# A change to a kernel

A Trainium2 kernel in Tile. Each change is traced through the code before it is run; then its result is given, and at the end why.

## The inputs

From the reference program:

~~~python
kernel_name = 'mk_conv_attn_hybrid_d4_conv_nhwc128_9c205d'
~~~

The reference program's inputs, by name, type and shape:

~~~text
x: float32 [8, 56, 56, 128]
L0_conv_w_in: float32 [128, 128]
L0_conv_b_in: float32 [128]
L0_conv_dw_w: float32 [128, 1, 3, 3]
L0_conv_dw_b: float32 [128]
L0_conv_bn_g: float32 [128]
L0_conv_bn_b: float32 [128]
L0_conv_bn_m: float32 [128]
L0_conv_bn_v: float32 [128]
L0_conv_w_off: float32 [128, 72]
L0_conv_b_off: float32 [72]
L0_conv_w_msk: float32 [128, 36]
L0_conv_b_msk: float32 [36]
L0_conv_w_out: float32 [128, 128]
L0_conv_b_out: float32 [128]
L0_conv_ln1_g: float32 [128]
L0_conv_ln1_b: float32 [128]
L0_conv_w_fc1: float32 [128, 512]
L0_conv_b_fc1: float32 [512]
L0_conv_w_fc2: float32 [512, 128]
L0_conv_b_fc2: float32 [128]
L0_conv_ln2_g: float32 [128]
L0_conv_ln2_b: float32 [128]
L0_conv_gamma1: float32 [128]
L0_conv_gamma2: float32 [128]
L2_attn_W_k: float32 [128, 128]
L2_attn_W_q: float32 [128, 128]
L2_attn_W_v: float32 [128, 128]
L2_attn_W_o: float32 [128, 128]
L2_ffn_gate_w: float32 [64, 128]
L2_ffn_gate_b: float32 [64]
L2_ffn_weight1: float32 [64, 129, 512]
L2_ffn_weight2: float32 [64, 513, 128]
L3_attn_w_in: float32 [384, 128]
L3_attn_w_out: float32 [128, 128]
L3_attn_b_out: float32 [128]
L3_attn_ln_w: float32 [128]
L3_ffn_gate_w: float32 [64, 128]
L3_ffn_gate_b: float32 [64]
L3_ffn_weight1: float32 [64, 129, 512]
L3_ffn_weight2: float32 [64, 513, 128]
~~~

## The kernel

This version passes the check below. Parts that the changes do not touch are left out, as marked.

~~~python
from contextlib import ExitStack
import concourse.bass as bass
import concourse.tile as tile
from concourse import mybir
from concourse._compat import with_exitstack
from concourse.masks import make_identity
F32 = mybir.dt.float32
I32 = mybir.dt.int32
U32 = mybir.dt.uint32
AF = mybir.ActivationFunctionType
ALU = mybir.AluOpType
AX = mybir.AxisListType
PSUM = bass.MemoryType.PSUM
DRAM = bass.MemoryType.DRAM
NB, IH, IW, C = 8, 56, 56, 128
S = IH * IW
T = 112
NT = S // T
GT = 4
NG = NT // GT
QC = GT * T
KT = -(-S // 128)
PW = IW + 2
GRP, NP, CG = 4, 9, 32
GP = GRP * NP
NPOS = (PW - 2) * PW + PW - 1
PT = -(-NPOS // 128)
XPAD = PT * 128 + PW + 2
VW = IW + 4
PH, PX, NX = 7, 4, 14
SW = PX + 4
KP = (PH + 4) * SW
R4 = 4 * C
WB, WCOLS, WSTEP, WITER, WEPS = 64, NB * S * C // 64, 9, 5, 0.01
WHALF = WCOLS // 2
HD, DK = 8, 16
H3, D3 = 4, 32
E, HID, EG = 64, 512, 4
AHEAD = 4
# ... lines 40 to 45 stand in the diff
    pass
def make_consts(tc, pool):
    nc = tc.nc
    k = Consts()
    k.ident = pool.tile([128, 128], F32, name="ident")
    make_identity(nc, k.ident)
    k.eps = pool.tile([128, 1], F32, name="eps_col")
    nc.vector.memset(k.eps, EPS)
    k.mhalf = pool.tile([128, 32], F32, name="mhalf")
    nc.vector.memset(k.mhalf, -0.5)
    k.ones = pool.tile([1, 128], F32, name="ones_row")
    nc.vector.memset(k.ones, 1.0)
    k.expert = pool.tile([128, E], F32, name="expert")
    nc.vector.tensor_tensor(k.expert, k.ident[:, :E], k.ident[:, E:], ALU.add)
    return k
def row_bc(nc, pool, ap, parts, name):
    t = pool.tile([parts, ap.shape[-1]], F32, name=name)
    nc.sync.dma_start(t, ap.partition_broadcast(parts))
    return t
def col(nc, pool, ap, name):
    n = ap.shape[0] // 128
    t = pool.tile([128, n], F32, name=name)
    with nc.allow_non_contiguous_dma(reason="a small vector over the partitions"):
        nc.sync.dma_start(t, ap.rearrange("(n p) -> p n", p=128))
    return t
def norm_stats(nc, k, pool, x, n, tag):
    st = pool.tile([T, n, 6], F32, tag=tag + "st", name=tag + "st")
    mv = pool.tile([T, n, 2], F32, tag=tag + "mv", name=tag + "mv")
    rs = pool.tile([T, n], F32, tag=tag + "rs", name=tag + "rs")
    for i in range(n):
        nc.vector.bn_stats(st[:, i], x[:, i])
        nc.vector.bn_aggr(mv[:, i], st[:, i])
    nc.scalar.activation(rs, mv[:, :, 1], AF.Sqrt, bias=k.eps[:T])
    nc.vector.reciprocal(rs, rs)
    return mv, rs
def normalize(nc, out, x, mv, rs, i):
    nc.vector.tensor_scalar(
        out, x, mv[:, i, 0:1], rs[:, i : i + 1], ALU.subtract, ALU.mult
    )
def transpose_group(nc, k, ps, tag, dst, src, copy):
    p = ps.tile([128, GT, T], F32, tag=tag, name="p_tr")
    for i in range(GT):
        nc.tensor.transpose(p[:, i, :], src[:, i, :], k.ident[:T, :T])
    copy(dst, p.rearrange("p a b -> p (a b)"))
def conv_layer(tc, k, x, w, z):
    nc = tc.nc
    n_batch = x.shape[0]
    with ExitStack() as ctx:
        cp = ctx.enter_context(tc.tile_pool(name="l0c", bufs=1))
        dp = ctx.enter_context(tc.tile_pool(name="l0d", bufs=1, space=DRAM))
# ... lines 96 to 98 left out
        q.om = dp.tile([n_batch, T, NT, 3 * GP], F32, name="om_d")
        q.strips = dp.tile([n_batch, NX, VW, SW, C], F32, name="strips")
        q.tab = dp.tile([PT * 128 * GRP, 4 * CG], F32, name="tab")
# ... lines 102 to 125 left out
        with ExitStack() as pre:
            ip = pre.enter_context(tc.tile_pool(name="l0i", bufs=1))
            hp = pre.enter_context(tc.tile_pool(name="l0h", bufs=2))
# ... lines 129 to 153 left out
            rows = q.strips.rearrange("n k y s c -> (n k) y (s c)")
# ... lines 155 to 164 left out
            for i in range(2):
                xp = ip.tile([C, PW, PW], F32, name=f"xp{i}")
                nc.gpsimd.memset(xp, 0.0)
                images.append(xp)
            for n in range(n_batch):
# ... lines 170 to 173 left out
                xp = images[n % 2]
# ... lines 175 to 207 left out
                acc = hp.tile([C, IH, IW], F32, name="acc")
# ... lines 209 to 258 left out
        taken = nc.values_load(near[0:1, 0:1], min_val=0, max_val=1)
# ... lines 260 to 275 left out
def advance(gens, n=1):
    for g in list(gens[:n]):
        try:
            next(g)
        except StopIteration:
            gens.remove(g)
def sample_near(tc, k, q, n_batch):
    nc = tc.nc
    with ExitStack() as ctx:
        bp = ctx.enter_context(tc.tile_pool(name="snb", bufs=1))
        op = ctx.enter_context(tc.tile_pool(name="sno", bufs=1))
        xp = ctx.enter_context(tc.tile_pool(name="snx", bufs=3))
        hp = ctx.enter_context(tc.tile_pool(name="snh", bufs=1))
        rp = ctx.enter_context(tc.tile_pool(name="snr", bufs=2))
        wp = ctx.enter_context(tc.tile_pool(name="snw", bufs=2))
# ... lines 291 to 293 left out
        WS = KP * GRP + SW * GRP - (PX - 1) * GRP
# ... lines 295 to 301 left out
        def weights(n):
            nc.gpsimd.memset(windows[:, :, :, : 5 * GRP], 0.0)
            for r0 in range(0, PH, 2):
# ... lines 305 to 328 left out
                for p in range(NP):
                    i, j = p // 3, p % 3
                    pr = rp.tile([T, 2 * PX, 3, 3 * GRP], F32, name="pr")[:, : n_r * PX]
# ... lines 332 to 341 left out
        def turn(t):
            first = t * WS - (t // PX * SW + t % PX) * GRP
# ... lines 344 to 374 left out
        def finish(n, r, xt, zt):
            p = ps.tile([C, QC], F32, tag="m", name="p_y")
            nc.tensor.matmul(
                p,
                q.w_out,
                smp[:, r * GT : (r + 1) * GT].rearrange("p t a -> p (t a)"),
                start=True,
                stop=True,
            )
            yT = wp.tile([C, QC], F32, name="yT")
            nc.scalar.activation(yT, p, AF.Identity, bias=q.b_out)
            yield from mlp(tc, k, q, wp, ps, n, r, yT, xt, zt)
# ... lines 387 to 413 left out
    st = wp.tile([T, GT, 6], F32, name="st")
    mv = wp.tile([T, GT, 2], F32, name="mv")
    rs = wp.tile([T, GT], F32, name="rs")
# ... lines 417 to 477 left out
        bp = ctx.enter_context(tc.tile_pool(name="sab", bufs=1))
        wp = ctx.enter_context(tc.tile_pool(name="saw", bufs=1))
# ... lines 480 to 482 left out
        with tc.tile_pool(name="sac", bufs=1) as tp:
            corner_table(tc, k, q, x, n, tp, ps)
        with tc.tile_pool(name="saa", bufs=1) as tp:
# ... lines 486 to 526 left out
def corner_table(tc, k, q, x, n, bp, ps):
# ... lines 528 to 532 left out
    xp = bp.tile([C, XPAD], F32, name="xp")
# ... lines 534 to 552 left out
    for i in range(PT):
# ... lines 554 to 567 left out
        src = p.rearrange("p c (g d) -> p g c d", g=GRP)
# ... lines 569 to 579 left out
def corners(tc, q, n, bp, idx, wt):
# ... lines 581 to 589 left out
    py = bp.tile([T, 1], F32, name="py")
# ... lines 591 to 619 left out
    at = bp.tile([T, 2, NT, GP], F32, name="at")
# ... lines 621 to 632 left out
    low = bp.tile([T, 2, NT, GP], F32, name="low")
# ... lines 634 to 660 left out
def whiten_layer(tc, k, z, y):
    nc = tc.nc
    n_half = -(-WCOLS // WSTEP) // 2
    first = (0, -WHALF % WSTEP)
# ... lines 665 to 668 left out
    with ExitStack() as ctx:
        bp = ctx.enter_context(tc.tile_pool(name="l1b", bufs=1))
        wp = ctx.enter_context(tc.tile_pool(name="l1w", bufs=3))
# ... lines 672 to 686 left out
        for h in range(2):
            rows = slice(h * WB, (h + 1) * WB)
# ... lines 689 to 730 left out
        sq = bp.tile([WB, WB], F32, name="sq")
# ... lines 732 to 749 left out
        zm = k.ident[:WB, :WB]
        for _ in range(WITER):
# ... lines 752 to 765 left out
        both = bp.tile([2 * WB, 2 * WB], F32, name="both")
        nc.vector.memset(both, 0.0)
        nc.vector.tensor_copy(both[:WB, :WB], dm)
        p = ps2.tile([2 * WB, WB], F32, tag="ns", name="p_low")
        nc.tensor.matmul(p[WB:], k.ident[:WB, :WB], dm, start=True, stop=True)
        nc.vector.tensor_copy(both[WB:, WB:], p[WB:])
        for c in range(0, WHALF, WC):
            nc.vector.tensor_scalar(
                x[:, c : c + WC], x[:, c : c + WC], mean, None, ALU.subtract
            )
            o = wp.tile([2 * WB, WC], F32, name="o")
            for i in range(0, WC, 512):
                p = ps.tile([2 * WB, 512], F32, tag="m", name="p_o")
                nc.tensor.matmul(
                    p, both, x[:, c + i : c + i + 512], start=True, stop=True
# ... lines 781 to 783 left out
                else:
                    nc.scalar.copy(o[:, i : i + 512], p)
            for h in range(2):
                nc.sync.dma_start(
                    yf[:, h * WHALF + c : h * WHALF + c + WC],
                    o[h * WB : (h + 1) * WB],
                )
def load_tokens(nc, dst, src):
    nc.sync.dma_start(dst, src.rearrange("(t p) c -> p t c", p=T))
def norm_and_transpose(nc, k, pool, ps, tag, x, xn, xT):
    mv, rs = norm_stats(nc, k, pool, x, NT, "nt")
    for t in range(NT):
        normalize(nc, xn[:, t], x[:, t], mv, rs, t)
    for g in range(NG):
        transpose_group(
            nc,
            k,
            ps,
            tag,
            xT[:, g * QC : (g + 1) * QC],
            xn[:, g * GT : (g + 1) * GT],
            nc.scalar.copy if g % 2 else nc.vector.tensor_copy,
# ... lines 806 to 812 stand in the diff
        cp = ctx.enter_context(tc.tile_pool(name="akc", bufs=1))
        bp = ctx.enter_context(tc.tile_pool(name="akb", bufs=2))
        ps = ctx.enter_context(tc.tile_pool(name="akp", bufs=6, space=PSUM))
        vas = []
        for i in range(2):
            va = cp.tile([128, 2, KT, 4, 32], F32, name=f"va{i}")
            nc.gpsimd.memset(va, 0.0)
            nc.gpsimd.memset(va[:, :, : KT - 1, :, DK : DK + 1], 1.0)
            nc.gpsimd.memset(va[: S - 128 * (KT - 1), :, KT - 1, :, DK : DK + 1], 1.0)
            vas.append(va)
        tops = cp.tile([128, n_b], F32, name="tops")
        wk = w.wk.rearrange("p h d -> p (h d)")
        for n in range(n_b):
# ... lines 826 to 831 stand in the diff
                nc.vector.bn_stats(st[:, i], t_sb[:, i])
                nc.vector.bn_aggr(mv[:, i], st[:, i])
            rs = rsqrt(nc, k, bp, mv, NT)
            xT = bp.tile([C, S], F32, name="xT")
            for g in range(NG):
                xn = bp.tile([T, GT, C], F32, name="xn")
                for i in range(GT):
                    normalize(nc, xn[:, i], t_sb[:, g * GT + i], mv, rs, g * GT + i)
                transpose_group(
                    nc, k, ps, "m", xT[:, g * QC : (g + 1) * QC], xn, nc.scalar.copy
                )
            kT = bp.tile([128, 2, S], F32, name="kT", bufs=1)
            for g in range(2):
                for c in range(NG):
                    cols = slice(c * QC, (c + 1) * QC)
                    p = ps.tile([128, QC], F32, tag="m", name="p_h")
                    nc.tensor.matmul(
                        p, wk[:, g * 128 : (g + 1) * 128], xT[:, cols], start=True, stop=True
                    )
                    if c % 2:
                        nc.scalar.activation(
                            kT[:, g, cols], p, AF.Identity, bias=w.one16, scale=DK**-0.25
                        )
                    else:
                        nc.vector.tensor_scalar(
                            kT[:, g, cols], p, DK**-0.25, w.one16, ALU.mult, ALU.add
                        )
                nc.sync.dma_start(kT_out[n, g], kT[:, g])
            va = vas[n % 2]
            for t, m in key_tiles():
                p = ps.tile([128, 2, 4, DK], F32, tag="m", name="p_v")
                nc.tensor.matmul(
                    p[:m].rearrange("p g j d -> p (g j d)"),
                    xT[:, t * 128 : t * 128 + m],
# ... lines 866 to 869 left out
                if t % 2:
                    nc.scalar.copy(va[:m, :, t, :, :DK], p[:m])
                else:
                    nc.vector.tensor_copy(va[:m, :, t, :, :DK], p[:m])
            for g in range(2):
                nc.sync.dma_start(va_out[n, g], va[:, g].rearrange("p t j d -> p (t j d)"))
            sq = bp.tile([128, 2 * KT * 4, DK], F32, name="sq", bufs=1)
            v = va.rearrange("p g t j d -> p (g t j) d")[:, :, :DK]
            nc.gpsimd.tensor_tensor(sq, v, v, ALU.mult)
            top = bp.tile([128, 2 * KT * 4], F32, name="top")
            nc.vector.tensor_reduce(top, sq, AX.X, ALU.add)
            nc.vector.tensor_reduce(tops[:, n : n + 1], top, AX.X, ALU.max)
        col = cp.tile([128, 1], F32, name="top_c")
        nc.vector.tensor_reduce(col, tops, AX.X, ALU.max)
        p = ps.tile([1, 128], F32, tag="m", name="p_tc")
        nc.tensor.transpose(p, col, k.ident)
        one = cp.tile([1, 1], F32, name="top_1")
        nc.vector.tensor_reduce(one, p, AX.X, ALU.max)
        p = ps.tile([128, 1], F32, tag="m", name="p_low")
        nc.tensor.matmul(p, k.ones, one, start=True, stop=True)
        nc.vector.tensor_scalar(low, p, -(DK**-0.5), None, ALU.mult)
        nc.vector.tensor_scalar(small, low[:1], -SMALL, None, ALU.is_ge)
        nc.vector.tensor_scalar(low, low, 1.0, None, ALU.subtract)
        nc.vector.tensor_tensor(low, low, w.one16, ALU.mult)
def rsqrt(nc, k, pool, mv, n):
    m = mv.shape[0]
    rs = pool.tile([m, n], F32, name="rs")
# ... lines 897 to 1026 stand in the diff
    nc = tc.nc
    n_b = yv.shape[1]
    with tc.For_i(0, n_b) as n:
        with tc.tile_pool(name="tok1", bufs=1) as tp:
            t = tp.tile([T, NT, C], F32, name="t")
            for h in range(2):
                nc.sync.dma_start(t[h * IW : (h + 1) * IW], yv[h, n])
            with ExitStack() as ctx:
                bp = ctx.enter_context(tc.tile_pool(name="aab", bufs=1))
                wp = ctx.enter_context(tc.tile_pool(name="aaw", bufs=2))
                att = bp.tile([T, NT, C], F32, name="att")
                for g in range(2):
                    attention_any(tc, k, w, kT_in[n, g], va_in[n, g], att, g)
                psm = ctx.enter_context(tc.tile_pool(name="aam", bufs=2, space=PSUM))
                for g in range(NG):
                    tiles = slice(g * GT, (g + 1) * GT)
                    aT = wp.tile([C, QC], F32, name="aT")
                    transpose_group(nc, k, psm, "m", aT, att[:, tiles], nc.scalar.copy)
                    p = psm.tile([T, GT, C], F32, tag="m", name="p_o")
                    for i in range(GT):
                        nc.tensor.matmul(
                            p[:, i], aT[:, i * T : (i + 1) * T], w.wo, start=True, stop=True
                        )
                    nc.vector.tensor_tensor(t[:, tiles], t[:, tiles], p, ALU.add)
            nc.sync.dma_start(t_g[n].rearrange("(t p) c -> p t c", p=T), t)
    with ExitStack() as ctx:
        bp = ctx.enter_context(tc.tile_pool(name="arb", bufs=1))
        wp = ctx.enter_context(tc.tile_pool(name="arw", bufs=2))
        ps = ctx.enter_context(tc.tile_pool(name="arp", bufs=4, space=PSUM))
        for n in range(n_b):
            t = bp.tile([T, NT, C], F32, name="t")
            load_tokens(nc, t, t_g[n])
            nc.sync.dma_start(t_out[n].rearrange("(t p) c -> p t c", p=T), t)
            xT = bp.tile([C, S], F32, name="xT")
            norm_and_transpose(nc, k, wp, ps, "m", t, t, xT)
            pr = bp.tile([E, S], F32, name="pr")
            for c in range(NG):
                cols = slice(c * QC, (c + 1) * QC)
                p = ps.tile([E, QC], F32, tag="m", name="p_g")
                nc.tensor.matmul(p, gate_w, xT[:, cols], start=True, stop=True)
                nc.vector.tensor_scalar(pr[:, cols], p, gate_b, None, ALU.add)
            for _ in choose(nc, k, wp, ps, pr, t_out[n], routes[n], pooled[:, n]):
                pass
def divide(nc, k, wp, psm, av_sb, att, g, c):
    p = psm.tile([T, GT, 4, 32], F32, tag="m", name="p_av")
    for i in range(GT):
        nc.tensor.transpose(
            p[:, i].rearrange("p j d -> p (j d)"),
            av_sb[:, i * T : (i + 1) * T],
            k.ident,
        )
    r = wp.tile([T, GT, 4], F32, name="r")
    nc.vector.reciprocal(r, p[:, :, :, DK])
    nc.vector.tensor_tensor(
        att[:, c * GT : (c + 1) * GT, 64 * g : 64 * g + 64].rearrange(
            "p i (j d) -> p i j d", j=4
        ),
        p[:, :, :, :DK],
        r.unsqueeze(3).to_broadcast([T, GT, 4, DK]),
        ALU.mult,
    )
def attention_any(tc, k, w, kT_in, va_in, att, g):
    nc = tc.nc
    with ExitStack() as ctx:
        bp = ctx.enter_context(tc.tile_pool(name="anb", bufs=1))
        wp = ctx.enter_context(tc.tile_pool(name="anw", bufs=3))
        pss = ctx.enter_context(tc.tile_pool(name="ans", bufs=2, space=PSUM))
        psa = ctx.enter_context(tc.tile_pool(name="ana", bufs=2, space=PSUM))
        psm = ctx.enter_context(tc.tile_pool(name="anm", bufs=2, space=PSUM))
        kT = bp.tile([128, S], F32, name="kT")
        nc.sync.dma_start(kT, kT_in)
        va = bp.tile([128, KT, 4, 32], F32, name="va")
# ... lines 1099 to 1105 left out
        for t in range(NT):
            for j in range(4):
                rows = slice(32 * j, 32 * j + DK)
# ... lines 1109 to 1139 left out
        for c in range(NG):
            av = psa.tile([128, QC], F32, tag="av", name="av")
            for t, m in key_tiles():
                for jj in range(2):
                    s = pss.tile([128, 2, 512], F32, tag="s", name="p_s")
                    for u in range(2):
                        rows = slice(32 * (2 * jj + u), 32 * (2 * jj + u) + 32)
# ... lines 1147 to 1164 left out
            av_sb = wp.tile([128, QC], F32, name="av_sb")
            nc.vector.tensor_copy(av_sb, av)
            divide(nc, k, wp, psm, av_sb, att, g, c)
def choose(nc, k, wp, ps, pr, t_in, route, pooled):
# ... lines 1169 to 1171 left out
    at = wp.tile([E, TOP], U32, name="at")
# ... lines 1173 to 1198 left out
    for _ in range(4):
        yield
    rows = wp.tile([128, NC], I32, name="rows")
# ... lines 1202 to 1205 left out
    for _ in range(4):
        yield
    st = wp.tile([128, NC, 6], F32, name="cst")
    mv = wp.tile([128, NC, 2], F32, name="cmv")
# ... lines 1210 to 1212 left out
    rs = rsqrt(nc, k, wp, mv, NC)
# ... lines 1214 to 1233 left out
class Spread:
    def __init__(self, tc, pool, n_b):
# ... lines 1236 to 1238 left out
        self.rows = pool.tile([128, n_b, NC], I32, name="s_r")
    def prepare(self, tc, n, wp, route, t_in, first):
# ... lines 1241 to 1247 left out
        rows = wp.tile([128, NC], I32, name="rows")
# ... lines 1249 to 1259 left out
                out = wp.tile([128, TOP * E], F32, name="same")
# ... lines 1261 to 1267 left out
    def run(self, tc, oe_in, dest):
        nc = tc.nc
        n_b = oe_in.shape[0]
# ... lines 1271 to 1273 left out
        with tc.tile_pool(name="spp", bufs=4, space=PSUM) as ps:
            for n in range(n_b):
                p = ps.tile([128, NC, C], F32, name="p_s")
# ... lines 1277 to 1295 left out
class Experts:
# ... lines 1297 to 1317 left out
    def run(self, k, pooled, out):
        tc = self.tc
        nc = tc.nc
        n_b = pooled.shape[1]
        with ExitStack() as ctx:
            cp = ctx.enter_context(tc.tile_pool(name="exc", bufs=1))
# ... lines 1324 to 1331 left out
            for q in range(n_q):
                w1, w2 = loaded[q]
                p = ps.tile([128, HID], F32, tag="h", name="p_h")
                rows = [p[32 * j : 32 * j + 32] for j in range(EG)]
# ... lines 1336 to 1383 left out
def context_sums(tc, k, w, t_in, xT_out, tot, den):
    nc = tc.nc
    n_b = len(t_in)
    with ExitStack() as ctx:
        cp = ctx.enter_context(tc.tile_pool(name="csc", bufs=1))
        bp = ctx.enter_context(tc.tile_pool(name="csb", bufs=3))
        wp = ctx.enter_context(tc.tile_pool(name="csw", bufs=3))
# ... lines 1391 to 1393 left out
        def group(n, g):
# ... lines 1395 to 1400 left out
            rs, mv = group_stats(nc, k, wp, t)
            yield
            ms = minus_mean(nc, wp, rs, mv)
            xn = wp.tile([T, GT, C], F32, name="xn", bufs=6)
            scale_shift(nc, xn, t, rs, ms)
            yield
            xT = wp.tile([C, QC], F32, name="xT")
# ... lines 1408 to 1441 left out
def group_stats(nc, k, pool, x):
    st = pool.tile([T, GT, 6], F32, name="st")
    mv = pool.tile([T, GT, 2], F32, name="mv")
# ... lines 1445 to 1457 left out
def context_weights(tc, k, w, pool, tot, den):
    nc = tc.nc
    cw = pool.tile([C, C], F32, name="cw")
    with ExitStack() as ctx:
        bp = ctx.enter_context(tc.tile_pool(name="cwb", bufs=1))
# ... lines 1463 to 1465 left out
        sums = bp.tile([C, C], F32, name="sums")
# ... lines 1467 to 1492 left out
def query_bound(tc, k, w, w_in, low, small):
    nc = tc.nc
    with ExitStack() as ctx:
        bp = ctx.enter_context(tc.tile_pool(name="qbb", bufs=1))
# ... lines 1497 to 1499 left out
        sq = bp.tile([C, C], F32, name="sq")
# ... lines 1501 to 1515 left out
def linear_layer(tc, k, w, low, cw, t_in, xT_in, t_out, out, gate_w, gate_b, routes, pooled):
    nc = tc.nc
    n_b = pooled.shape[1]
    G = GT * H3
    with ExitStack() as ctx:
        bp = ctx.enter_context(tc.tile_pool(name="llb", bufs=2))
        wp = ctx.enter_context(tc.tile_pool(name="llw", bufs=3))
        ps = ctx.enter_context(tc.tile_pool(name="llp", bufs=8, space=PSUM))
        st_of = {}
        def group(n, g):
            if g == 0:
                t = bp.tile([T, NT, C], F32, name="t")
                load_tokens(nc, t, t_in[n])
                pr = bp.tile([E, S], F32, name="pr")
                st_of[n] = t, pr
            t, pr = st_of[n]
            t = t[:, g * GT : (g + 1) * GT]
            xT = wp.tile([C, QC], F32, name="xT")
# ... lines 1534 to 1565 left out
            sq = wp.tile([T, GT], F32, name="sq")
# ... lines 1567 to 1570 left out
            rs = wp.tile([T, GT], F32, name="rs")
            nc.vector.tensor_scalar(rs, sq, 1.0 / C, EPS, ALU.mult, ALU.add)
            nc.gpsimd.tensor_tensor(rs, rs, k.mhalf[:T, :GT], ALU.pow)
            yield
            for i in range(GT):
                nc.vector.scalar_tensor_tensor(
                    y[:, i], p[:, i], rs[:, i : i + 1], w.ln_w, ALU.mult, ALU.mult
# ... lines 1578 to 1580 left out
            rs, mv = group_stats(nc, k, wp, t)
            yield
            ms = minus_mean(nc, wp, rs, mv)
            xn = wp.tile([T, GT, C], F32, name="xn")
            scale_shift(nc, xn, t, rs, ms)
            if g == NG - 1:
                for d in (t_out[n], out[n]):
# ... lines 1588 to 1590 left out
            transpose_group(nc, k, ps, "m", nT, xn, nc.scalar.copy)
            yield
            p = ps.tile([E, QC], F32, tag="m", name="p_g")
            nc.tensor.matmul(p, gate_w, nT, start=True, stop=True)
            nc.scalar.activation(
                pr[:, g * QC : (g + 1) * QC], p, AF.Identity, bias=gate_b
            )
            if g == NG - 1:
                yield from choose(nc, k, wp, ps, pr, t_out[n], routes[n], pooled[:, n])
        pipeline([group(n, g) for n in range(n_b) for g in range(NG)], 1)
def transposed(nc, k, pool, ps, ap, name):
    m = ap.shape[0] // 128
# ... lines 1603 to 1605 left out
    for i in range(m):
        p = ps.tile([128, 128], F32, tag="tr", name="p_tr")
        nc.tensor.transpose(p, raw[:, i], k.ident)
        nc.vector.tensor_copy(t[:, i * 128 : (i + 1) * 128], p)
    return t
def gate_weights(nc, k, pool, ps, gate_w, gate_b, name):
    raw = pool.tile([E, C], F32, name=name + "_raw")
    nc.sync.dma_start(raw, gate_w)
    p = ps.tile([C, E], F32, tag="tr", name="p_tr")
    nc.tensor.transpose(p, raw, k.ident[:E, :E])
    t = pool.tile([C, E], F32, name=name)
    nc.vector.tensor_copy(t, p)
    b = pool.tile([E, 1], F32, name=name + "_b")
    with nc.allow_non_contiguous_dma(reason="one bias on each partition"):
        nc.sync.dma_start(b, gate_b.unsqueeze(1))
    return t, b
def token_layers(tc, k, a, y, out):
    nc = tc.nc
    n_b = out.shape[0]
    with ExitStack() as ctx:
        cp = ctx.enter_context(tc.tile_pool(name="tlc", bufs=1))
        dp = ctx.enter_context(tc.tile_pool(name="tld", bufs=1, space=DRAM))
# ... lines 1628 to 1633 stand in the diff
        routes = [
            [dp.tile([2, TOP, E], F32, name=f"route{i}_{n}") for n in range(n_b)]
            for i in range(2)
        ]
        oe_d = [dp.tile([n_b, E, C], F32, name=f"oe_d{i}") for i in range(2)]
        w = Consts()
        with tc.tile_pool(name="tlp", bufs=2, space=PSUM) as ps:
            wkT = transposed(nc, k, cp, ps, a["L2_attn_W_k"], "wkT")
            w.wk = cp.tile([C, HD, 32], F32, name="wk")
            nc.vector.memset(w.wk, 0.0)
            nc.vector.tensor_copy(
                w.wk[:, :, :DK], wkT.rearrange("p (h d) -> p h d", h=HD)
            )
            w.wv = wkT
            w.wo = transposed(nc, k, cp, ps, a["L2_attn_W_o"], "wo")
            w.w_in = transposed(nc, k, cp, ps, a["L3_attn_w_in"], "w_in")
            w.w_out = transposed(nc, k, cp, ps, a["L3_attn_w_out"], "w_out")
            gates = [
                gate_weights(
                    nc, k, cp, ps, a[f"L{i}_ffn_gate_w"], a[f"L{i}_ffn_gate_b"], f"gate{i}"
                )
                for i in (2, 3)
            ]
        w.b_out = row_bc(nc, cp, a["L3_attn_b_out"], C, "b_out")
        w.ln_w = row_bc(nc, cp, a["L3_attn_ln_w"], T, "ln_w")
        w.one16 = cp.tile([128, 1], F32, name="one16")
        nc.vector.tensor_reduce(w.one16, k.ident[:, DK::32], AX.X, ALU.add)
# ... lines 1661 to 1679 stand in the diff
        den = mp.tile([C, 1], F32, name="den")
        context_sums(tc, k, w, t_a, xT_d, tot, den)
        with tc.tile_pool(name="ex3", bufs=AHEAD) as xp:
            ex = Experts(tc, xp, a["L3_ffn_weight1"], a["L3_ffn_weight2"], AHEAD)
            cw = context_weights(tc, k, w, mp, tot, den)
            dest = (cw, t_a, xT_d, t_c, out, *gates[1], routes[1], pooled[1])
            taken = nc.values_load(small3[0:1, 0:1], min_val=0, max_val=1)
            with tc.If(taken > 0) as both:
                linear_layer(tc, k, w, low3, *dest)
            with both.Else():
                linear_layer(tc, k, w, None, *dest)
            flat = out.rearrange("n s c -> (n s) c")
            firsts = [n * S for n in range(n_b)]
            run_experts(
                tc, k, ex, pooled[1], oe_d[1], routes[1], t_c, firsts, [flat] * n_b
            )
def run_experts(tc, k, ex, pooled, oe, routes, t_in, firsts, dests):
    with ExitStack() as ctx:
        sp = ctx.enter_context(tc.tile_pool(name="rxs", bufs=1))
        wp = ctx.enter_context(tc.tile_pool(name="rxw", bufs=3))
        spread = Spread(tc, sp, len(t_in))
        todo = [
            spread.prepare(tc, n, wp, routes[n], t_in[n], firsts[n])
            for n in range(len(t_in))
        ]
        for _ in ex.run(k, pooled, oe):
            advance(todo, 2)
        while todo:
            advance(todo, 2)
        spread.run(tc, oe, lambda n: dests[n][:, :])
@with_exitstack
def conv_attn_hybrid_kernel(ctx, tc, a, out):
    cp = ctx.enter_context(tc.tile_pool(name="const", bufs=1))
    dp = ctx.enter_context(tc.tile_pool(name="between", bufs=1, space=DRAM))
    n_b = a["x"].shape[0]
    k = make_consts(tc, cp)
    z = dp.tile([IH, n_b, IW, C], F32, name="z")
    y = dp.tile([IH, n_b, IW, C], F32, name="y")
# ... lines 1718 to 1726 left out
_FFN = ["gate_w", "gate_b", "weight1", "weight2"]
# ... lines 1728 to 1735 left out
_OUT = ((NB, IH, IW, C), "float32")
def kernel(**inputs):
# ... lines 1738 to 1748 left out
    shape, dtype = _OUT
# ... lines 1750 to 1756 left out
~~~

## The check

Each version is built for the chip and then run in the instruction-level simulator with its race detector on. The run must end, and the outputs must be finite and agree with the reference within bounds. A version can fail by a data race, a semaphore race, a deadlock, NaN or inf, wrong values, a read of memory that it has not written, or a refusal by the build. The simulator fills memory that was never written with NaN and refuses most reads of bytes that still belong to an earlier tile. Tile gives a tile its slot at its first write; tiles of one tag take their slots in the order in which the code first writes them, while other ready work may be reordered; a deadlock over slots is found when the kernel is built.

## Change 1, to the kernel above

~~~diff
--- before.py
+++ after.py
@@ -40,6 +40,9 @@
 EPS = 1e-5
 TOP = 8
 NC = TOP * E // 128
+QB, NQ = 384, 8
+KB = QB // 128
+LAG = 6
 SMALL = 60.0
 SMALL3 = 40.0
 class Consts:
@@ -806,7 +809,7 @@
         )
 def key_tiles():
     return [(t, min(128, S - 128 * t)) for t in range(KT)]
-def attention_keys(tc, k, w, yv, kT_out, va_out, low, small):
+def attention_keys(tc, k, w, yv, tok, kT_out, va_out, low, small):
     nc = tc.nc
     n_b = yv.shape[1]
     with ExitStack() as ctx:
@@ -826,6 +829,7 @@
             t_sb = bp.tile([T, NT, C], F32, name="t")
             for h in range(2):
                 nc.sync.dma_start(t_sb[h * IW : (h + 1) * IW], yv[h, n])
+            nc.sync.dma_start(tok[n].rearrange("(t p) c -> p t c", p=T), t_sb)
             mv = bp.tile([T, NT, 2], F32, name="mv")
             st = bp.tile([T, NT, 6], F32, name="st")
             for i in range(NT):
@@ -897,130 +901,285 @@
     nc.vector.tensor_scalar(rs, mv[:, :, 1], EPS, None, ALU.add)
     nc.gpsimd.tensor_tensor(rs, rs, k.mhalf[:m, :n], ALU.pow)
     return rs
-def attend(tc, k, w, low, yv, kT_in, va_in, t_out, gate_w, gate_b, routes, pooled):
+def query_blocks():
+    tiles = key_tiles()
+    ends = [KB * b for b in range(NQ)] + [KT]
+    return [
+        (128 * a, min(128 * b, S) - 128 * a, tiles[a:b]) for a, b in zip(ends, ends[1:])
+    ]
+def attend(tc, k, w, low, tok, kT_in, va_in, t_out, gate_w, gate_b, routes, pooled):
     nc = tc.nc
-    n_b = yv.shape[1]
+    n_b = len(tok)
+    blocks = query_blocks()
+    last = NQ - 1
     with ExitStack() as ctx:
-        kp = ctx.enter_context(tc.tile_pool(name="atk", bufs=2))
+        kp = ctx.enter_context(tc.tile_pool(name="atk", bufs=1))
         bp = ctx.enter_context(tc.tile_pool(name="atb", bufs=1))
-        wp = ctx.enter_context(tc.tile_pool(name="atw", bufs=2))
-        ep = ctx.enter_context(tc.tile_pool(name="ate", bufs=3))
-        psm = ctx.enter_context(tc.tile_pool(name="atm", bufs=3, space=PSUM))
-        pss = ctx.enter_context(tc.tile_pool(name="ats", bufs=2, space=PSUM))
+        wp = ctx.enter_context(tc.tile_pool(name="atw", bufs=1))
+        ep = ctx.enter_context(tc.tile_pool(name="ate", bufs=2))
+        tp = ctx.enter_context(tc.tile_pool(name="att", bufs=2))
+        xp = ctx.enter_context(tc.tile_pool(name="atx", bufs=3))
+        pss = ctx.enter_context(tc.tile_pool(name="ats", bufs=5, space=PSUM))
         psa = ctx.enter_context(tc.tile_pool(name="ata", bufs=1, space=PSUM))
-        ctx.enter_context(tc.manual_schedule(engines={nc.tensor.engine}))
+        psx = ctx.enter_context(tc.tile_pool(name="atp", bufs=1, space=PSUM))
+        psm = ctx.enter_context(tc.tile_pool(name="atm", bufs=1, space=PSUM))
+        ctx.enter_context(
+            tc.manual_schedule(
+                engines={
+                    e.engine for e in (nc.tensor, nc.scalar, nc.vector, nc.gpsimd, nc.sync)
+                }
+            )
+        )
         parts = [(n, g) for n in range(n_b) for g in range(2)]
-        steps = [(n, g, c, t, m) for n, g in parts for c in range(NG) for t, m in key_tiles()]
-        keys, queries, exps, later = {}, {}, {}, []
-        att = bp.tile([T, NT, C], F32, name="att")
+        steps = []
+        for u in range(len(parts)):
+            for b in reversed(range(NQ)):
+                for a in reversed(range(b + 1)):
+                    for i, (_, m) in enumerate(blocks[a][2]):
+                        steps.append((u, b, a, i, m))
+                if b != last:
+                    steps.append((u, b, last, KB, S - 128 * (KT - 1)))
+        keys, queries, exps, squares, sums = {}, {}, {}, {}, {}
+        jobs, adds, later = [], [], []
+        att = bp.tile([128, KT, C], F32, name="att")
         pr = bp.tile([E, S], F32, name="pr")
-        def load_keys(n, g):
-            kT = kp.tile([128, S], F32, name="kT")
-            nc.sync.dma_start(kT, kT_in[n, g])
-            va = kp.tile([128, KT, 4, 32], F32, name="va")
-            nc.sync.dma_start(va.rearrange("p t j d -> p (t j d)"), va_in[n, g])
-            keys[n, g] = kT, va
-        def make_queries(n, g, c):
-            q = wp.tile([128, QC], F32, name="q", bufs=3)
-            nc.vector.tensor_scalar(
-                q, keys[n, g][0][:, c * QC : (c + 1) * QC], low, None, ALU.add
+        acc = [bp.tile([128, w_], F32, name=f"acc{b}") for b, (_, w_, _) in enumerate(blocks)]
+        done = [0] * NQ
+        def load_keys(u, b):
+            first, width, tiles = blocks[b]
+            n, g = parts[u]
+            kT = kp.tile([128, width], F32, name=f"kT{b}")
+            nc.sync.dma_start(kT, kT_in[n, g, :, first : first + width])
+            va = kp.tile([128, len(tiles), 4, 32], F32, name=f"va{b}")
+            nc.sync.dma_start(
+                va.rearrange("p t j d -> p (t j d)"),
+                va_in[n, g, :, first : first + 128 * len(tiles)],
             )
-            queries[n, g, c] = q
-        def scores(n, g, c, t, m):
-            kT, q = keys[n, g][0], queries[n, g, c]
-            ss = [psm.tile([128, QC], F32, tag="m", name="p_s") for _ in range(2)]
-            s2 = pss.tile([128, 2, 512], F32, name="p_s2")
-            ss += [s2[:, 0, :QC], s2[:, 1, :QC]]
+            keys[u, b] = kT, va
+        def by_square(a):
+            return a[:, :QB].rearrange("p (k s i) -> p s k i", s=4, i=32)
+        def in_order(a):
+            return a[:, :QB].rearrange("p (s k i) -> p s k i", s=4, i=32)
+        def make_queries(u, b):
+            kT, width = keys[u, b][0], blocks[b][1]
+            q = wp.tile([128, QB + 64], F32, name="q", bufs=2)
+            nc.vector.tensor_scalar(in_order(q), by_square(kT), low, None, ALU.add)
+            if width > QB:
+                nc.vector.tensor_scalar(q[:, QB:width], kT[:, QB:], low, None, ALU.add)
+            queries[u, b] = q
+        def scores(u, b, a, i, m):
+            kT, q, width = keys[u, a][0], queries[u, b], blocks[b][1]
+            e = ep.tile([128, 4, QB + 64], F32, name="e")
+            ss = [pss.tile([128, 512], F32, tag="s", name="p_s") for _ in range(4)]
             for j in range(4):
                 rows = slice(32 * j, 32 * j + 32)
                 nc.tensor.matmul(
-                    ss[j][:m],
-                    kT[rows, t * 128 : t * 128 + m],
-                    q[rows],
+                    ss[j][:m, :width],
+                    kT[rows, 128 * i : 128 * i + m],
+                    q[rows, :width],
                     start=True,
                     stop=True,
                 )
-            e = ep.tile([128, 4, QC], F32, name="e")
-            for j in range(2):
-                nc.scalar.activation(e[:m, j], ss[j][:m], AF.Exp)
-            nc.scalar.activation(e[:m, 2:], s2[:m, :, :QC], AF.Exp)
-            exps[n, g, c, t] = e
-        def finish(n, g, c, av_sb):
-            tiles = slice(c * GT, (c + 1) * GT)
-            divide(nc, k, wp, psm, av_sb, att, g, c)
+            for j in range(4):
+                nc.scalar.activation(e[:m, j, :width], ss[j][:m, :width], AF.Exp)
+            exps[u, b, a, i] = e
+        def transpose_squares(u, b, a, i):
+            if i == 0:
+                squares[u, b, a] = tp.tile([128, 4, KB, 4, KB * 32], F32, name="sq")
+            sq = squares[u, b, a]
+            for j in (0, 2):
+                nc.vector.transpose(
+                    sq[:, :, i, j : j + 2].rearrange("p s j c -> p j s c"),
+                    exps[u, b, a, i][:, j : j + 2, :QB].rearrange(
+                        "p j (s c) -> p j s c", s=4
+                    ),
+                )
+        def move_squares(u, b, a):
+            sq = squares.pop((u, b, a)).rearrange("p s a j c -> p s (a j c)")
+            x = xp.tile([128, 4, KB * 4 * KB * 32], F32, name="x")
+            for r in range(4):
+                for src in (0, 2, 1, 3):
+                    dst = (src + r) % 4
+                    nc.sync.dma_start(
+                        x[32 * dst : 32 * dst + 32, src], sq[32 * src : 32 * src + 32, dst]
+                    )
+            jobs.append([u, b, a, x.rearrange("p s (a f) -> p (s a) f", a=KB), 0])
+        def weigh(av, u, b, i, m, e, start, stop):
+            for j in range(4):
+                out = av[32 * j : 32 * j + 32]
+                if len(e[j].shape) == 3:
+                    out = out.rearrange("p (a i) -> p a i", i=32)
+                nc.tensor.matmul(out, keys[u, b][1][:m, i, j, :], e[j], start=start, stop=stop)
+        def from_squares():
+            u, b, a, x, i = jobs[0]
+            if i == 0:
+                sums[0] = psx.tile([128, QB], F32, tag="x", name="avx")
+            e = [x[:, :, (KB * j + i) * 32 : (KB * j + i) * 32 + 32] for j in range(4)]
+            weigh(sums[0], u, b, i, 128, e, i == 0, i == KB - 1)
+            jobs[0][4] += 1
+            if i == KB - 1:
+                jobs.pop(0)
+                take(u, a, sums[0])
+        def take(u, b, av):
+            width = blocks[b][1]
+            to = acc[b]
+            if done[b]:
+                to = wp.tile([128, QB], F32, name="more", bufs=2)
+                nc.scalar.copy(to, av[:, :QB])
+                adds.append((b, to))
+            else:
+                nc.scalar.copy(by_square(to), in_order(av))
+                if width > QB:
+                    nc.scalar.copy(to[:, QB:], av[:, QB:width])
+            done[b] += 1
+            if done[b] == NQ - b:
+                adds.append((b, u))
+        def add():
+            while adds:
+                b, more = adds.pop(0)
+                if isinstance(more, int):
+                    later.append(finish(*parts[more], b))
+                else:
+                    to = by_square(acc[b])
+                    nc.vector.tensor_tensor(to, to, in_order(more), ALU.add)
+        def finish(n, g, b):
+            first, width, tiles = blocks[b]
+            spans = [(128, slice(0, KB), slice(first, first + QB))]
+            if width > QB:
+                spans.append((64, slice(KB, KB + 1), slice(first + QB, first + width)))
+            here = att[:, KB * b : KB * b + len(tiles)]
+            p = psm.tile([128, KB + 1, 4, 32], F32, tag="m", name="p_av")
+            for i, (_, m) in enumerate(tiles):
+                nc.tensor.transpose(
+                    p[:m, i].rearrange("p j d -> p (j d)"),
+                    acc[b][:, 128 * i : 128 * i + m],
+                    k.ident,
+                )
+            done[b] = 0
+            r = wp.tile([128, KB + 1, 4], F32, name="r", bufs=2)
+            for m, i, _ in spans:
+                nc.vector.reciprocal(r[:m, i], p[:m, i, :, DK])
+                nc.vector.tensor_tensor(
+                    here[:m, i, 64 * g : 64 * g + 64].rearrange("p i (j d) -> p i j d", j=4),
+                    p[:m, i, :, :DK],
+                    r[:m, i].unsqueeze(3).to_broadcast([m, i.stop - i.start, 4, DK]),
+                    ALU.mult,
+                )
             yield
             if g == 0:
                 return
-            t_sb = wp.tile([T, GT, C], F32, name="t")
-            for h in range(2):
-                nc.sync.dma_start(t_sb[h * IW : (h + 1) * IW], yv[h, n, :, tiles, :])
-            aT = wp.tile([C, QC], F32, name="aT")
-            transpose_group(nc, k, psm, "m", aT, att[:, tiles], nc.vector.tensor_copy)
-            yield
-            p = psm.tile([T, GT, C], F32, tag="m", name="p_o")
-            for i in range(GT):
+            t_sb = wp.tile([128, KB + 1, C], F32, name="t", bufs=2)
+            for m, i, s in spans:
+                nc.sync.dma_start(
+                    t_sb[:m, i], tok[n][s].rearrange("(t p) c -> p t c", p=m)
+                )
+            aT = wp.tile([C, QB + 64], F32, name="aT")
+            p = psm.tile([C, 512], F32, tag="m", name="p_tr")
+            for i, (_, m) in enumerate(tiles):
+                nc.tensor.transpose(
+                    p[:, 128 * i : 128 * i + m], here[:m, i], k.ident[:m, :m]
+                )
+            nc.vector.tensor_copy(aT[:, :width], p[:, :width])
+            yield
+            p = psm.tile([128, KB + 1, C], F32, tag="m", name="p_o")
+            for i, (_, m) in enumerate(tiles):
                 nc.tensor.matmul(
-                    p[:, i], aT[:, i * T : (i + 1) * T], w.wo, start=True, stop=True
-                )
-            nc.vector.tensor_tensor(t_sb, t_sb, p, ALU.add)
-            nc.sync.dma_start(
-                t_out[n].rearrange("(t p) c -> p t c", p=T)[:, tiles], t_sb
+                    p[:m, i], aT[:, 128 * i : 128 * i + m], w.wo, start=True, stop=True
+                )
+            st = wp.tile([128, KB + 1, 6], F32, name="st")
+            mv = wp.tile([128, KB + 1, 2], F32, name="mv")
+            rs = wp.tile([128, KB + 1], F32, name="rs")
+            for m, i, s in spans:
+                nc.vector.tensor_tensor(t_sb[:m, i], t_sb[:m, i], p[:m, i], ALU.add)
+                nc.sync.dma_start(
+                    t_out[n][s].rearrange("(t p) c -> p t c", p=m), t_sb[:m, i]
+                )
+                for c in range(i.start, i.stop):
+                    nc.vector.bn_stats(st[:m, c], t_sb[:m, c])
+                    nc.vector.bn_aggr(mv[:m, c], st[:m, c])
+                nc.vector.tensor_scalar(rs[:m, i], mv[:m, i, 1], EPS, None, ALU.add)
+                nc.gpsimd.tensor_tensor(
+                    rs[:m, i], rs[:m, i], k.mhalf[:m, : i.stop - i.start], ALU.pow
+                )
+            yield
+            xn = wp.tile([128, KB + 1, C], F32, name="xn")
+            for i, (_, m) in enumerate(tiles):
+                nc.vector.tensor_scalar(
+                    xn[:m, i],
+                    t_sb[:m, i],
+                    mv[:m, i, 0:1],
+                    rs[:m, i : i + 1],
+                    ALU.subtract,
+                    ALU.mult,
+                )
+            yield
+            xT = wp.tile([C, QB + 64], F32, name="xT")
+            p = psm.tile([C, 512], F32, tag="m", name="p_tr")
+            for i, (_, m) in enumerate(tiles):
+                nc.tensor.transpose(p[:, 128 * i : 128 * i + m], xn[:m, i], k.ident[:m, :m])
+            nc.vector.tensor_copy(xT[:, :width], p[:, :width])
+            yield
+            p = psm.tile([E, 512], F32, tag="m", name="p_g")
+            nc.tensor.matmul(p[:, :width], gate_w, xT[:, :width], start=True, stop=True)
+            nc.vector.tensor_scalar(
+                pr[:, first : first + width], p[:, :width], gate_b, None, ALU.add
             )
-            st = wp.tile([T, GT, 6], F32, name="st")
-            mv = wp.tile([T, GT, 2], F32, name="mv")
-            for i in range(GT):
-                nc.vector.bn_stats(st[:, i], t_sb[:, i])
-                nc.vector.bn_aggr(mv[:, i], st[:, i])
-            rs = rsqrt(nc, k, wp, mv, GT)
-            yield
-            xn = wp.tile([T, GT, C], F32, name="xn")
-            for i in range(GT):
-                normalize(nc, xn[:, i], t_sb[:, i], mv, rs, i)
-            yield
-            xT = wp.tile([C, QC], F32, name="xT")
-            transpose_group(nc, k, psm, "m", xT, xn, nc.vector.tensor_copy)
-            yield
-            p = psm.tile([E, QC], F32, tag="m", name="p_g")
-            nc.tensor.matmul(p, gate_w, xT, start=True, stop=True)
-            nc.vector.tensor_scalar(
-                pr[:, c * QC : (c + 1) * QC], p, gate_b, None, ALU.add
-            )
-            yield
-            if c == NG - 1:
+            yield
+            ready.append(n)
+            if ready.count(n) == NQ:
                 yield from choose(nc, k, wp, psm, pr, t_out[n], routes[n], pooled[:, n])
-        load_keys(*parts[0])
-        make_queries(0, 0, 0)
+        ready = []
+        loads = [(u, b) for u in range(1, len(parts)) for b in reversed(range(NQ))]
+        def reload():
+            while loads:
+                u, b = loads[0]
+                if (u - 1, b) not in used or any(j[:2] == [u - 1, b] for j in jobs):
+                    return
+                load_keys(*loads.pop(0))
+        used = set()
+        for b in reversed(range(NQ)):
+            load_keys(0, b)
+        make_queries(0, last)
         scores(*steps[0])
         av = None
-        for i, (n, g, c, t, m) in enumerate(steps):
-            if c == 0 and t == 0:
-                u = parts.index((n, g)) + 1
-                if u < len(parts):
-                    load_keys(*parts[u])
-            if t == KT // 2:
-                u = i + KT
-                if u < len(steps):
-                    make_queries(*steps[u][:3])
+        for i, (u, b, a, c, m) in enumerate(steps):
             if i + 1 < len(steps):
                 scores(*steps[i + 1])
-            if t == 0:
+            if a < b:
+                transpose_squares(u, b, a, c)
+            add()
+            if i % 2:
                 advance(later)
-                av = psa.tile([128, QC], F32, tag="av", name="av")
-            e = exps.pop((n, g, c, t))
-            for j in range(4):
-                nc.tensor.matmul(
-                    av[32 * j : 32 * j + 32, :],
-                    keys[n, g][1][:m, t, j, :],
-                    e[:m, j, :],
-                    start=(t == 0),
-                    stop=(t == KT - 1),
-                )
-            if t == KT - 1:
-                av_sb = wp.tile([128, QC], F32, name="av_sb")
-                nc.vector.tensor_copy(av_sb, av)
-                later.append(finish(n, g, c, av_sb))
-            elif t % 2:
-                advance(later)
+            if i + 3 < len(steps) and steps[i + 3][:2] != steps[i + 2][:2]:
+                make_queries(*steps[i + 3][:2])
+            opens = i == 0 or steps[i - 1][:2] != (u, b)
+            closes = i + 1 == len(steps) or steps[i + 1][:2] != (u, b)
+            if opens:
+                av = psa.tile([128, 512], F32, tag="av", name="av")
+            e = exps.pop((u, b, a, c))
+            width = blocks[b][1]
+            weigh(
+                av[:, :width],
+                u,
+                a,
+                c,
+                m,
+                [e[:m, j, :width] for j in range(4)],
+                opens,
+                closes,
+            )
+            if closes:
+                take(u, b, av)
+                used.add((u, b))
+            waiting = sum(KB - j[4] for j in jobs)
+            if waiting > LAG or (jobs and i + 1 == len(steps)):
+                from_squares()
+            if a < b and c == KB - 1:
+                move_squares(u, b, a)
+            reload()
+        while jobs:
+            from_squares()
+        add()
         while later:
             advance(later)
 def attend_any(tc, k, w, yv, kT_in, va_in, t_out, gate_w, gate_b, routes, pooled, t_g):
@@ -1628,6 +1787,7 @@
         t_a = [dp.tile([S, C], F32, name=f"t_a{n}") for n in range(n_b)]
         t_c = [dp.tile([S, C], F32, name=f"t_c{n}") for n in range(n_b)]
         t_g = dp.tile([n_b, S, C], F32, name="t_g")
+        tok = [dp.tile([S, C], F32, name=f"tok{n}") for n in range(n_b)]
         kT_d = dp.tile([n_b, 2, 128, S], F32, name="kT_d")
         va_d = dp.tile([n_b, 2, 128, KT * 128], F32, name="va_d")
         xT_d = dp.tile([n_b, C, S], F32, name="xT_d")
@@ -1661,19 +1821,19 @@
         yv = y.rearrange("(t a) n w c -> a n w t c", a=2)
         low = cp.tile([128, 1], F32, name="low")
         small = cp.tile([1, 1], I32, name="small")
-        attention_keys(tc, k, w, yv, kT_d, va_d, low, small)
+        attention_keys(tc, k, w, yv, tok, kT_d, va_d, low, small)
         pooled = [cp.tile([C, n_b, E], F32, name=f"pooled{i}") for i in range(2)]
         low3 = cp.tile([128, 1], F32, name="low3")
         small3 = cp.tile([1, 1], I32, name="small3")
         query_bound(tc, k, w, a["L3_attn_w_in"], low3, small3)
-        with tc.tile_pool(name="ex2", bufs=AHEAD - 1) as xp:
-            ex = Experts(tc, xp, a["L2_ffn_weight1"], a["L2_ffn_weight2"], AHEAD - 1)
-            dest = (t_a, *gates[0], routes[0], pooled[0])
-            taken = nc.values_load(small[0:1, 0:1], min_val=0, max_val=1)
-            with tc.If(taken > 0) as both:
-                attend(tc, k, w, low, yv, kT_d, va_d, *dest)
-            with both.Else():
-                attend_any(tc, k, w, yv, kT_d, va_d, *dest, t_g)
+        dest = (t_a, *gates[0], routes[0], pooled[0])
+        taken = nc.values_load(small[0:1, 0:1], min_val=0, max_val=1)
+        with tc.If(taken > 0) as both:
+            attend(tc, k, w, low, tok, kT_d, va_d, *dest)
+        with both.Else():
+            attend_any(tc, k, w, yv, kT_d, va_d, *dest, t_g)
+        with tc.tile_pool(name="ex2", bufs=AHEAD) as xp:
+            ex = Experts(tc, xp, a["L2_ffn_weight1"], a["L2_ffn_weight2"], AHEAD)
             run_experts(tc, k, ex, pooled[0], oe_d[0], routes[0], t_a, [0] * n_b, t_a)
         mp = ctx.enter_context(tc.tile_pool(name="tlm", bufs=1))
         tot = mp.tile([C, C], F32, name="tot")
~~~

### Trace

1. The hunks in order:
- Constants `QB=384, NQ=8, KB=3, LAG=6`.
- `attention_keys` takes `tok` and stores `t_sb` to `tok[n]` (DRAM, sync).
- `attend` is rewritten: blocks of 384 queries, per-block tags `kT{b}`/`va{b}` in `atk` (bufs=1), `e` (2), `sq` (2), `x` (3). PSUM tags are `s` (5), `av` (1), `x` (1), `m` (1), with `manual_schedule` over five engines.
- `token_layers` creates `tok`.
- The call passes `tok`, and pool `ex2` now opens after the If.

2. Names and bytes of `tok`. `nc.sync.dma_start(tok[n].rearrange("(t p) c -> p t c", p=T), t_sb)` covers 28*112 = 3136 rows, all of S. `finish` reads rows `first` to `first+384` and, for block 7, rows 3072 to 3136 with p=64. Every row is written before `attend` by `attention_keys`. Closed.

3. PSUM count. 5 + 1 + 1 + 1 = 8 banks. A `p_s` tile is 512*4 = 2048 B, and `p_o` is 4*128*4 = 2048 B, so each is one bank. Eight banks exist per partition. Closed.

4. Blocks. `ends` is [0,3,...,21,25]. Block 0 is (0, 384, 3 tiles). Block 3 is (1152, 384, 3 tiles). Block 7 is (2688, 448, 4 tiles), whose last tile has m=64. The `va` load for block 7 reads 2688 to 3200, and `va_d` has 25*128 = 3200 columns. Closed.

5. Is the column order right? `in_order(q) <- by_square(kT)` puts column k*128+s*32+i at s*96+k*32+i. The DVE transpose works on 32x32 blocks, so `sq` partition 32Q+i holds query i, and column (s, a, j, k, r) holds key 32Q+r. `move_squares` copies quadrant src, slot dst to `x[32*dst.., src]`; partition s*32+i is then the key position in tile k of block b. `e[j] = x[:, :, (3j+i)*32 : +32]` is [128, 12, 32], ordered (s, a, r), the same as `in_order`. `take` undoes it. The transposed use needs symmetric scores: `low` is nonzero only on the row where kT is 1, so they are symmetric. Closed, values agree.

6. Are all key/query pairs met once? For query block b, direct steps cover a <= b, squares cover keys of b' > b (first 384 only), and the extra step `(u, b, last, KB, 64)` covers the last 64 keys. `done[b]` ends at 1 + (7-b) = NQ-b. Closed, but the extra step reads `keys[u, 7]` in every pass down to b=0.

7. Flags on `av`: `opens` is true on the first step of a pass, `closes` on the last, all at one width. `avx` starts at i==0 and stops at i==2. They lie in different banks. No accumulation conflict.

8. When do blocks get reloaded? `atk` has bufs=1, so the tile of (1,7) takes the slot of (0,7). The guard is `if (u - 1, b) not in used or any(j[:2] == [u - 1, b] for j in jobs): return`, and `used.add((u, b))` runs when pass b closes. Does anything read keys[0,7] after that? Step 6 says yes: `scores` takes `kT = keys[u, a][0]` with a=7, and `weigh` takes `keys[u, a][1]`, in passes 6 to 0.

9. Counting the trips for u=0. Pass 7 is steps 0 to 24: a=7 is 0-3, a=6 is 4-6, a=0 is 22-24. Moves occur at 6, 9, 12, with `waiting` 3, 6, 9. From step 13 each step drains one piece, and each third step adds three. After step 24, `waiting` is 9 with jobs (7,2), (7,1), (7,0). Steps 25-27 (b=6, a=6) drain (7,2), leaving 6. Steps 28-30 do not drain, since 6 > 6 is false; the move at 30 makes 9. Steps 31-33 drain (7,1), and 34-36 drain (7,0). At step 36 the guard is satisfied for b=7, and `load_keys(1, 7)` is traced. The first extra read of keys[0,7] in pass 6 is step 46, its scores traced at step 45. Others follow in passes 5 to 0.

10. Is this only a late load or a cycle? The slot of `kT7` frees when every accessor of the old tile is finished, the last being the extra step of pass 0. The load's DMA must wait for that. The schedule is manual for `nc.sync` too, so the move at step 39, `move_squares(0, 6, 2)`, is on sync behind the load.

11. The other side of the cycle. After step 36 the jobs are (6,5), (6,4), (6,3). They are drained in 37-39, 40-42, 43-45. Step 46 runs `from_squares` on (6,2), whose `x` is written by the DMAs of step 39. Those DMAs sit behind the load. The tensor engine is manual as well, and its matmuls run in program order per the Trainium skill's TensorE page. The extra-step matmuls of passes 5 to 0, which read `kT7` and `va7` of u=0, are behind that `avx` matmul. So load waits for release, release waits for tensor, tensor waits for `x`, and `x` waits behind the load. The cycle has no way out.

12. Could separate slots or another queue break it? `kp` is bufs=1 and each tag is `kT{b}`, so there is one slot. Both `load_keys` and `move_squares` issue from `nc.sync`. No exit there. Blocks 6 to 0 would be sound, since later passes use only a <= b plus block 7.

13. Remaining places, briefly. `acc` reuse: `take` writes with `done[b]` reset in `finish` after the transposes, and `later` advances every second step, ahead of u=1 takes. SBUF: `x` 55,296 B, `sq` 36,864 B, `e` 14,336 B, keys about 25 KB, `att`, `pr`, `acc` about 38 KB; roughly 170 KB, plus small tiles. The full total cannot be formed, as constants are left out. Operands: GpSimd ops in `finish` touch only SBUF, and DVE `tensor_tensor` has one PSUM input.

14. Weighing. The column orders, counts and banks hold. The early reload of block 7 at step 36, before its reads at step 45 and later, forms a slot-and-queue cycle that is certain under the fixed order. The build is expected to find it while allocating slots, before any values are compared. The forecast is a deadlock; the remaining doubt is whether the builder reports the stale tile another way.

Verdict before the run: it deadlocks (chance of passing: 4 in 100).

### Result

The version deadlocked.

~~~text
DeadlockException: Deadlock detected!
Tile kT7_21869 (needed by I-21870, InstDMACopy from kernel.py::952) is waiting for a slot of tag 'kT7' (without tag= or offset=, a tile's tag is its name) of pool 'atk' (bufs=1); all of that tag's slots are held by kT7_20838.
Tile sq_22067 (needed by I-22068, InstStreamTranspose from kernel.py::991) is waiting for a slot of tag 'sq' (without tag= or offset=, a tile's tag is its name) of pool 'att' (bufs=2); all of that tag's slots are held by sq_21886, sq_21976.
Tile e_22080 (needed by I-22089, InstActivation from kernel.py::984) is waiting for a slot of tag 'e' (without tag= or offset=, a tile's tag is its name) of pool 'ate' (bufs=2); all of that tag's slots are held by e_22012, e_22054.
Tile p_s_22107 (needed by I-22111, InstMatmult from kernel.py::976) is waiting for a slot of tag 's' of pool 'ats' (bufs=5); all of that tag's slots are held by p_s_22081, p_s_22082, p_s_22083, p_s_22084, p_s_22106.
If the tiles on a line above must be live at the same time, raise bufs= for their tag or give some of them another tag.
  line 1913, in kernel: with tile.TileContext(nc) as tc:
~~~

## Trying a fix

Steps 8 to 11 found this fault: kT7_21869 waits for kT7_20838, still read by the later `(u, b, last, KB, ...)` steps behind `from_squares`, whose `x` DMAs queue behind the load. The held `sq`, `e` and `s` slots follow. The last 64 keys need their own double-buffered tiles.

~~~diff
--- before.py
+++ after.py
@@ -939,5 +939,5 @@
                         steps.append((u, b, a, i, m))
                 if b != last:
-                    steps.append((u, b, last, KB, S - 128 * (KT - 1)))
+                    steps.append((u, b, NQ, 0, S - 128 * (KT - 1)))
         keys, queries, exps, squares, sums = {}, {}, {}, {}, {}
         jobs, adds, later = [], [], []
@@ -957,4 +957,13 @@
             )
             keys[u, b] = kT, va
+            if b == last:
+                kz = kp.tile([128, width - QB], F32, name="kz", bufs=2)
+                nc.sync.dma_start(kz, kT_in[n, g, :, first + QB : first + width])
+                vz = kp.tile([128, 1, 4, 32], F32, name="vz", bufs=2)
+                nc.sync.dma_start(
+                    vz.rearrange("p t j d -> p (t j d)"),
+                    va_in[n, g, :, first + QB : first + QB + 128],
+                )
+                keys[u, NQ] = kz, vz
         def by_square(a):
             return a[:, :QB].rearrange("p (k s i) -> p s k i", s=4, i=32)
~~~

After pass 7 and its jobs nothing reads `kT7` or `va7` of that part, so the guard in `reload` becomes true for every block. The tail of the next part takes a second slot; the one it replaces after that was last read a whole part earlier. `NQ` is never below `b`, so no squares arise from it. The new tiles take 1,536 bytes per partition. SBUF space, whose total rests on left-out lines, and values never yet compared are the doubts; a pass is more likely. Chance of passing: 76 in 100.

The patched version passed the check.

The run confirms that the tail in its own two slots removes the deadlock, and that space and values hold; the patched version was not run on a chip. The patch cures the fault and keeps the early reload. It gives up 1,536 bytes per partition and two small loads per part, since `kT7` and `va7` still carry the tail. The forecast's "a whole part earlier" is false: the replaced tail was last read about 37 steps before.

## Why change 1 failed

The deciding rule, from the code and the message: under a fixed queue order, a load that takes an old tile's slot must not precede, on its queue, instructions on which a remaining read of the old tile depends. Before the change, `kp` had `bufs=2` and keys were loaded once per part, so the next load's slot had its last reader in an earlier part. Only the tensor queue was manual then.

On a chip. The build stops while the instructions are being ordered, so no program exists and nothing reaches a chip.

The trace in hindsight. Steps 8 to 10 decided it, and they hold: the guard opens at step 36 while later passes still read block 7.

Step 11 closes the loop through `x` at step 46. That cycle exists, but the reported one closes sooner. The loads behind which the moves of steps 39 and 42 queue likely leave `sq_21886` and `sq_21976` held, so the transpose of step 43 finds no slot. The `e` tiles of steps 43 and 44 then stay held, the activations of step 45 have no `e` slot, and the scores of step 46, the first that read `kT7` again, run out of `s` slots. So in the reported cycle the held `sq`, `e` and `s` slots are links and not consequences, as the try had them, and the tensor queue stops before the `from_squares` of step 46. The trace did not count the `sq` slots.

The result settles the doubt of step 14 about how the builder reports it. The patched version bears out step 12, that blocks 6 to 0 are sound, since their guard was left as it was. It also supports the findings on banks and column order. The SBUF total that step 13 left open fits, even with the added tail tiles.

To carry over. When a change moves a load earlier on a manually ordered queue, and the load takes the slot of a tile still in use, list every later step that still reads the old tile, special tail steps included. Then check which instructions behind the load on that queue those reads need, counting the slots of the tiles they free.
